# A change to a kernel

A Trainium2 kernel in raw Bass. Each change is traced through the code before it is run; then its result is given, and at the end why.

## The inputs

From the reference program:

~~~python
kernel_name = 'mk_seq_preln_d1_jaxref_r8_752ed8'
~~~

The reference program's inputs, by name, type and shape:

~~~text
L0_attn_x: float32 [8, 512, 128]
L0_attn_W_spec: float32 [128, 128]
L0_attn_W_decay: float32 [128, 64]
L0_attn_b_decay: float32 [64]
L0_attn_freqs: float32 [64]
L0_attn_W_out: float32 [128, 128]
L0_ffn_w_q: float32 [128, 2048]
L0_ffn_bn_gamma: float32 [2048]
L0_ffn_bn_beta: float32 [2048]
L0_ffn_keys: float32 [8, 32, 2, 128]
L0_ffn_down_embed: float32 [1024, 128]
L0_ffn_up_embed: float32 [1024, 128]
~~~

## The kernel

This version passes the check below. Parts that the changes do not touch are left out, as marked.

~~~python
from contextlib import ExitStack
import math
import concourse.bass as bass
from concourse import mybir
ALU = mybir.AluOpType
ACT = mybir.ActivationFunctionType
AX = mybir.AxisListType
F32 = mybir.dt.float32
F16 = mybir.dt.float16
BF16 = mybir.dt.bfloat16
U32 = mybir.dt.uint32
P = 128
D = 128
SEQ = 512
GROUPS = 8
TILES = SEQ // P
NTOK = GROUPS * SEQ
F = 64
H = 8
KD = 128
NK = 32
TOP = 8
HF = 2 * H
BROWS = 64 + HF
LO = 8
CH = TILES * H
COLS = SEQ // 2
EPS = 1e-5
ROUND = 1.5 * 2.0 ** 23
COARSE = 1.5 * 2.0 ** 10
WSCALE = 2.0 ** 14
RC, CC = 8, 2
RS, CS = P // RC, 2 * LO // CC
MID = (LO - 1) / 2.0
PAIRS = [(a, b) for a in range(TOP) for b in range(TOP) if (a + 1) * (b + 1) <= TOP]
NP = len(PAIRS)
SKIP = [(a + 1) * (b + 1) - 1 for a, b in PAIRS]
PLACE = [sum(TOP - k for k in SKIP[:c]) for c in range(NP + 1)]
AROWS = ((0, 1, 8), (1, 2, 4), (2, 4, 2), (4, 8, 1))
def wait(eng, sem, value):
    if isinstance(value, int) and value <= 0:
        return
    eng.wait_ge(sem, value)
class Chain:
    def __init__(self, eng, sem):
        self.eng, self.sem, self.n = eng, sem, 0
    def done(self, ins):
        ins.then_inc(self.sem, 1)
        self.n += 1
        return self.n
    def wait(self, n):
        self.eng.wait_ge(self.sem, n)
    def restart(self):
        if self.n:
# ... lines 55 to 57 left out
def touch(dve, sem, value, cell):
    wait(dve, sem, value)
    dve.memset(cell, 0.0)
def steps(eng, nstages, body):
    first = nstages - 1 + (nstages - 1) % 2
    last = GROUPS - GROUPS % 2
# ... lines 64 to 70 left out
def active(s, lag):
    return not isinstance(s, int) or 0 <= s - lag < GROUPS
def tail(s):
    return isinstance(s, int) and s >= GROUPS
def portions(s):
    return ((0, 1), (1, 2)) if tail(s) else ((0, 2),)
def inputs_first(s):
    return LO // 2 if isinstance(s, int) and s == GROUPS else LO
def build(nc, x, w_spec, w_decay, b_decay, freqs, w_out, w_q, bn_gamma, bn_beta, keys, down, up, out):
    with ExitStack() as whole:
        def sb(name, shape, dt=F32, ctx=whole):
            return ctx.enter_context(nc.sbuf_tensor(name, shape, dt))
        def sem(name):
            return whole.enter_context(nc.semaphore(name))
        banks = [whole.enter_context(nc.psum_tensor(f"bank{i}", [P, 512], F32)) for i in range(8)]
# ... lines 86 to 107 left out
        with ExitStack() as ctx:
# ... lines 109 to 171 left out
            with nc.Block() as block:
                @block.sync
                def _(sp):
                    sp.dma_start(x_sb[:, 0:2 * SEQ].rearrange("p (t d) -> p t d", d=D), xr[:, 0:2 * TILES, :]).then_inc(x_first, 16)
                    for dst, src in ((wspec[:, :], w_spec), (wswap[:, 0:F], w_spec[:, F:2 * F]),
                                     (wswap[:, F:2 * F], w_spec[:, 0:F]), (wout[:, :], w_out),
                                     (woutsw[0:F, :], w_out[F:2 * F, :]), (woutsw[F:P, :], w_out[0:F, :])):
                        sp.dma_start(dst, src).then_inc(w_in, 16)
                    sp.dma_start(x_sb[:, 2 * SEQ:].rearrange("p (t d) -> p t d", d=D), xr[:, 2 * TILES:, :]).then_inc(x_rest, 16)
                    for dst, src in ((gb_sb[0:HF, :], bn_gamma.rearrange("(j k) -> j k", k=KD)),
                                     (gb_sb[HF:2 * HF, :], bn_beta.rearrange("(j k) -> j k", k=KD)),
                                     (keys_sb[:, :, :, :], keys.rearrange("(a h) k p d -> (h k) a p d", a=2)),
                                     (down_sb[:, :, :], down.rearrange("(c l) d -> c l d", l=LO)),
                                     (up_sb[:, :, :], up.rearrange("(c l) d -> c l d", l=LO)),
                                     (wq_sb[:, :], w_q)):
                        sp.dma_start(dst, src).then_inc(w_late, 16)
                TABLE_STEPS = 13
                LATE, LATE_FIRST = 9, 4
                W_FREQ, W_IN, W_LATE = 16 * 2, 16 * 10, 16 * 6
                @block.gpsimd
                def _(pool):
                    pool.memset(half_pow[:, :], -0.5)
                    pool.memset(eps_row[:, :], EPS)
                    pool.iota(pos_t[:, :], pattern=[[1, SEQ]], base=0, channel_multiplier=0,
                              allow_small_or_imprecise_dtypes=True).then_inc(tables, 1)
                    pool.memset(zeros[:, :], 0.0)
                    pool.memset(ones[:, :], 1.0)
                    pool.memset(xn2[:, :, :, D:D + 1], 1.0).then_inc(consts, 1)
                    pool.wait_ge(consts, 1)
                    pool.affine_select(out=ident[:, :], in_=zeros[:, 0:P], compare_op=ALU.not_equal, fill=1.0,
                                       base=0, pattern=[[-1, P]], channel_multiplier=1).then_inc(consts, 1)
                    pool.affine_select(out=ident_w[:, :], in_=zeros[:, 0:P], compare_op=ALU.not_equal, fill=WSCALE,
                                       base=0, pattern=[[-1, P]], channel_multiplier=1)
                    def body(s, q):
                        g, g1, g2, r = s, s - 1, s - 2, 1 - q
                        if active(s, 0):
                            wait(pool, aggr1, g + 1)
                            chain.wait(chain.done(pool.tensor_tensor(ve1[:, q, :], mv1[:, q, :, 1], eps_row[:, :], ALU.add)))
                            pool.tensor_tensor(rs1[:, q, :], ve1[:, q, :], half_pow[:, 0:TILES], ALU.pow).then_inc(rstd1, 1)
                        if active(s, 1):
                            wait(pool, rotated, g1 + 1)
                            wait(pool, scanned, g1 - 1)
                            pool.tensor_tensor(pin[:, r, :], rot1[:, r, :], rot2[:, r, :], ALU.add).then_inc(pin_done, 1)
                        if active(s, 1):
                            if isinstance(s, int) and s == 1:
                                pool.wait_ge(sines, 2)
                            wait(pool, scanned, g1 + 1)
                            wait(pool, out_mm, g1 - 1)
                            pool.tensor_tensor(gcos[:, r, :], state[:, r, :], cosT[:, :], ALU.mult).then_inc(rot_out, 1)
                        if active(s, 2):
                            wait(pool, aggr2, g2 + 1)
                            with_eps = chain.done(pool.tensor_tensor(ve2[:, q, :], mv2[:, q, :, 1], eps_row[:, :], ALU.add))
                            pool.tensor_scalar(nm2[:, q, :], mv2[:, q, :, 0], -1.0, None, ALU.mult)
                            chain.wait(with_eps)
                            chain.wait(chain.done(pool.tensor_tensor(rs2[:, q, :], ve2[:, q, :], half_pow[:, 0:TILES], ALU.pow)))
                            pool.tensor_tensor(sh2[:, q, :], nm2[:, q, :], rs2[:, q, :], ALU.mult).then_inc(rstd2, 1)
                        chain.restart()
                    chain = Chain(pool, pool_chain)
                    steps(pool, 3, body)
                @block.scalar
                def _(act):
                    for dst, src, to in ((freq[0:F, :], freqs.rearrange("(f a) -> f a", a=1), f_in),
                                         (freq[F:P, :], freqs.rearrange("(f a) -> f a", a=1), f_in),
                                         (wdec[:, 0:F], w_decay, w_in), (wdec[:, F:2 * F], w_decay, w_in),
                                         (bdec[0:F, :], b_decay.rearrange("(f a) -> f a", a=1), w_in),
                                         (bdec[F:P, :], b_decay.rearrange("(f a) -> f a", a=1), w_in)):
                        act.dma_start(dst, src).then_inc(to, 16)
                    def late_copies(n0, n1):
                        for n in range(n0, n1):
                            act.wait_ge(late_mm, n + 1)
                            bank = late_p[n % 2]
                            if n < 4:
                                dst, src = wqT[:, 4 * n:4 * n + 4, :], bank[:, :].rearrange("p (j d) -> p j d", d=P)
                            elif n < 6:
                                dst = keysT[:, (n - 4) * H:(n - 3) * H, :]
                                src = bank[:, 0:H * NK].rearrange("p (h k) -> p h k", k=NK)
                            elif n < 8:
                                dst, src = downT[:, 4 * (n - 6):4 * (n - 5), :], bank[:, :].rearrange("p (j d) -> p j d", d=P)
                            else:
                                dst, src = gbT[:, :], bank[:, 0:2 * HF]
                            act.copy(dst, src).then_inc(late_ev, 1)
                    def body(s, q):
                        g, g1, g2, g3, r = s, s - 1, s - 2, s - 3, 1 - q
                        if isinstance(s, int) and s == 1:
                            act.wait_ge(table_step, TABLE_STEPS)
                            act.activation(cosT[:, :], ph[:, 1, :], ACT.Sin, scale=6.2831850).then_inc(sines, 1)
                            act.activation(sinT[:, :], ph[:, 2, :], ACT.Sin, scale=sgn[:, 0:1]).then_inc(sines, 1)
                            act.wait_ge(w_in, W_IN)
                        if active(s, 1):
                            wait(act, decay_mm, g1 + 1)
                            wait(act, scanned, g1 - 1)
                            act.activation(decay[:, r, :], dec_p[:, :], ACT.Sigmoid, bias=bdec[:, 0:1]).then_inc(decay_done, 1)
                        if active(s, 3):
                            wait(act, xn2_psum, g3 + 1)
                            act.copy(xn2T_all[:, bass.ds(g3 * SEQ, SEQ)], tp2[:, :]).then_inc(xn2T_done, 1)
                        if active(s, 0):
                            wait(act, xn1_psum, g + 1)
                            act.copy(xn1T[:, q, :], tp1[:, :]).then_inc(xn1T_done, 1)
                        if isinstance(s, int) and s == GROUPS:
                            late_copies(0, LATE_FIRST)
                        if isinstance(s, int) and s == GROUPS + 1:
                            late_copies(LATE_FIRST, LATE)
                        if active(s, 2) and not (isinstance(s, int) and s >= GROUPS):
                            wait(act, rstd2, g2 + 1)
                            for c in range(TILES):
                                ins = act.activation(xn2[:, q, c, 0:D], x_sb[:, bass.ds(g2 * SEQ + c * P, P)], ACT.Identity,
                                                     scale=rs2[:, q, c:c + 1], bias=sh2[:, q, c:c + 1])
                            ins.then_inc(xn2_done, 1)
                    steps(act, 4, body)
                @block.vector
                def _(dve):
                    done = [0]
                    def then(ins):
                        ins.then_inc(table_step, 1)
                        done[0] += 1
                        dve.wait_ge(table_step, done[0])
                    dve.memset(half_off[0:64, :], MID)
                    dve.memset(half_off[64:P, :], MID + LO)
# ... lines 290 to 309 left out
                    def times_sines(g1, r):
                        wait(dve, out_mm, g1 - 1)
                        wait(dve, scanned, g1 + 1)
                        dve.tensor_tensor(gsin[:, r, :], state[:, r, :], sinT[:, :], ALU.mult).then_inc(rot_out2, 1)
                    def body(s, q):
                        g, g1, g2, r = s, s - 1, s - 2, 1 - q
                        def tile(group, c):
                            return x_sb[:, bass.ds(group * SEQ + c * P, P)]
                        if active(s, 0):
                            if isinstance(s, int):
                                dve.wait_ge(x_first, 16)
                            else:
                                dve.wait_ge(x_rest, 16)
                            for c in range(TILES):
                                ins = dve.bn_stats(st1[:, q, c, :], tile(g, c))
                            chain.wait(chain.done(ins))
                            for c in range(TILES):
                                ins = dve.bn_aggr(mv1[:, q, c, :], st1[:, q, c, :])
                            ins.then_inc(aggr1, 1)
                        if isinstance(s, int) and s == 1:
                            dve.wait_ge(sines, 2)
                        if active(s, 1):
                            wait(dve, spec_mm, g1 + 1)
                            wait(dve, pin_done, g1 - 1)
                            dve.tensor_tensor(rot1[:, r, :], spec_u[:, :], cosT[:, :], ALU.mult)
                            dve.tensor_tensor(rot2[:, r, :], spec_s[:, :], sinT[:, :], ALU.mult).then_inc(rotated, 1)
                        if active(s, 0):
                            wait(dve, rstd1, g + 1)
                            wait(dve, xn1_psum, g - 1)
                            for c in range(TILES):
                                ins = dve.tensor_scalar(xn1[:, q, c * P:(c + 1) * P], tile(g, c), mv1[:, q, c, 0:1],
                                                        rs1[:, q, c:c + 1], ALU.subtract, ALU.mult)
                            ins.then_inc(xn1_done, 1)
                        if isinstance(s, int) and s == 0:
                            rotation_tables()
                        if active(s, 1):
                            wait(dve, pin_done, g1 + 1)
                            wait(dve, decay_done, g1 + 1)
                            wait(dve, rot_out, g1 - 1)
                            dve.tensor_tensor_scan(out=state[:, r, :], data0=decay[:, r, :], data1=pin[:, r, :],
                                                   initial=0.0, op0=ALU.mult, op1=ALU.add).then_inc(scanned, 1)
                        last = isinstance(s, int) and s >= GROUPS
                        if active(s, 1) and last:
                            times_sines(g1, r)
                        if active(s, 2):
                            wait(dve, out_mm, g2 + 1)
                            dve.tensor_tensor(x_sb[:, bass.ds(g2 * SEQ, SEQ)], out_p[:, :],
                                              x_sb[:, bass.ds(g2 * SEQ, SEQ)], ALU.add).then_inc(x1_done, 1)
                            touch(dve, x1_done, g2 + 1, idle[:, 2 * TILES + q:2 * TILES + q + 1])
                            for c in range(TILES):
                                ins = dve.bn_stats(st2[:, q, c, :], tile(g2, c))
                            chain.wait(chain.done(ins))
                            for c in range(TILES):
                                ins = dve.bn_aggr(mv2[:, q, c, :], st2[:, q, c, :])
                            ins.then_inc(aggr2, 1)
                        if active(s, 1) and not last:
                            times_sines(g1, r)
                        if active(s, 2) and last:
                            wait(dve, rstd2, g2 + 1)
                            for c in range(TILES):
                                ins = dve.tensor_scalar(xn2[:, q, c, 0:D], tile(g2, c), rs2[:, q, c:c + 1],
                                                        sh2[:, q, c:c + 1], ALU.mult, ALU.add)
                            ins.then_inc(xn2_done, 1)
                        chain.restart()
# ... lines 374 to 376 left out
                def _(pe):
                    pe.wait_ge(consts, 2)
                    pe.matmul(gram_p[:, 0:P + 1], zeros[:, 0:P], zeros[:, :], start=True, stop=False)
                    def late_transposes(n0, n1):
                        pe.wait_ge(w_late, W_LATE)
                        for n in range(n0, n1):
# ... lines 383 to 391 left out
                            elif n < 8:
                                for j in range(4):
                                    m = pe.transpose(bank[:, j * P:(j + 1) * P], down_sb[:, 4 * (n - 6) + j, :], ident[:, :])
                            else:
                                m = pe.transpose(bank[:, 0:2 * HF], gb_sb[:, :], ident[0:2 * HF, 0:2 * HF])
                            m.then_inc(late_mm, 1)
# ... lines 398 to 413 left out
                    def body(s, q):
                        g, g1, g2, g3, r = s, s - 1, s - 2, s - 3, 1 - q
                        if active(s, 1):
                            if isinstance(s, int) and s == 1:
                                pe.wait_ge(w_in, W_IN)
                            wait(pe, xn1T_done, g1 + 1)
                            wait(pe, rotated, g1)
                            pe.matmul(spec_u[:, :], wspec[:, :], xn1T[:, r, :], start=True, stop=True)
                            pe.matmul(spec_s[:, :], wswap[:, :], xn1T[:, r, :], start=True, stop=True).then_inc(spec_mm, 1)
                            wait(pe, decay_done, g1)
                            pe.matmul(dec_p[:, :], wdec[:, :], xn1T[:, r, :], start=True, stop=True).then_inc(decay_mm, 1)
                        if active(s, 2):
                            state_product(g2, q)
                        if active(s, 3):
                            norm2_products(g3, r)
                        if active(s, 0):
                            wait(pe, xn1_done, g + 1)
                            wait(pe, xn1T_done, g)
                            for c in range(TILES):
                                m = pe.transpose(tp1[:, c * P:(c + 1) * P], xn1[:, q, c * P:(c + 1) * P], ident[:, :])
                            m.then_inc(xn1_psum, 1)
                        if isinstance(s, int) and s == GROUPS:
                            late_transposes(0, LATE_FIRST)
                        if isinstance(s, int) and s == GROUPS + 1:
                            late_transposes(LATE_FIRST, LATE)
                    steps(pe, 4, body)
# ... lines 440 to 444 left out
            KEEP_BUSY = 8
            PER = 3
            SETS = [(b, range(b * PER, min((b + 1) * PER, HF))) for b in range((HF + PER - 1) // PER)]
            with nc.Block() as block:
                @block.sync
                def _(sp):
                    sp.wait_ge(xn2T_done, GROUPS)
                    for q in range(2):
                        sp.dma_start(xs[:, q, :], xn2T_all[:, q * SEQ:(q + 1) * SEQ]).then_inc(xs_in[q], 16)
                @block.vector
                def _(dve):
                    done = [0]
                    def then(ins):
                        ins.then_inc(fold, 1)
                        done[0] += 1
                        dve.wait_ge(fold, done[0])
                    dve.wait_ge(gram_done, 1)
                    then(dve.tensor_scalar(gram[:, :], gram_p[:, 0:P + 1], 1.0 / NTOK, None, ALU.mult))
                    for b, js in SETS:
                        dve.wait_ge(fold_t, b + 1)
                        t = banks[b][:, 0:len(js) * (P + 1)].rearrange("p (j d) -> p j d", d=P + 1)
                        dve.tensor_tensor(prod[:, js[0]:js[-1] + 1, :], t[:, :, 0:P], wqT[:, js[0]:js[-1] + 1, :], ALU.mult)
                        ins = dve.tensor_copy(stat[:, 0, js[0]:js[-1] + 1], t[:, :, P])
                    then(ins)
                    then(dve.tensor_reduce(stat[:, 1, :], prod[:, :, :], AX.X, ALU.add))
                    then(dve.tensor_tensor(stat[:, 2, :], stat[:, 0, :], stat[:, 0, :], ALU.mult))
                    then(dve.tensor_tensor(stat[:, 3, :], stat[:, 1, :], stat[:, 2, :], ALU.subtract))
                    then(dve.tensor_scalar(stat[:, 4, :], stat[:, 3, :], 0.0, EPS, ALU.max, ALU.add))
                    dve.wait_ge(fold_rs, 1)
                    then(dve.tensor_tensor(normA[:, :], stat[:, 5, :], gbT[:, 0:HF], ALU.mult))
                    then(dve.tensor_tensor(stat[:, 6, :], stat[:, 0, :], normA[:, :], ALU.mult))
                    normB3 = normB[:, :].rearrange("p (n j) -> p n j", j=HF)[:, 0:BROWS // HF:2, :]
                    then(dve.tensor_tensor(normB3, gbT[:, HF:2 * HF].unsqueeze(1).to_broadcast([P, 3, HF]),
                                           stat[:, 6, :].unsqueeze(1).to_broadcast([P, 3, HF]), ALU.subtract))
                    then(dve.tensor_tensor(keysA[:, :, :], keysT[:, :, :], normA[:, :].unsqueeze(2).to_broadcast([P, HF, NK]), ALU.mult))
                    assert done[0] == 10
                    dve.wait_ge(fold_b1, 1)
                    then(dve.tensor_tensor(bias[:, 0, :], banks[6][0:BROWS, :], own_block[:, :], ALU.mult))
                    then(dve.tensor_copy(fold_b[:, :], bias[:, 0, :]))
                    then(dve.tensor_tensor(bias[:, 1, :], bias[:, 0, :], fold_b[:, :], ALU.subtract))
                    then(dve.tensor_copy(fold_b[0:64, :], bias[0:64, 1, :]))
                    dve.tensor_tensor(fold_b[0:32, :], bias[0:32, 1, :], fold_b[0:32, :], ALU.subtract).then_inc(fold_ev, 1)
                @block.gpsimd
                def _(pool):
                    pool.memset(ones_b[:, :], 1.0)
                    pool.memset(normB[:, :], 0.0)
                    pool.memset(own_block[:, :], 0.0).then_inc(blocks, 1)
                    own = own_block[:, :].rearrange("p (j k) -> p j k", k=NK)
                    for n in range(3):
                        pool.wait_ge(blocks, n + 1)
                        pool.affine_select(out=own, in_=own, compare_op=ALU.not_equal, fill=1.0, base=-32 * n,
                                           pattern=[[-1, HF], [0, NK]], channel_multiplier=1).then_inc(blocks, 1)
                    pool.memset(low_off[:, :], -MID)
                    pool.memset(round_up[:, :], ROUND)
                    pool.memset(one[:, :], 1.0)
                    for c in range(NP):
                        pool.memset(pair_off[:, c:c + 1], -float(c))
                    for j in range(RC):
                        pool.memset(unrow[:, j:j + 1], -(ROUND + RS * j))
                    pool.wait_ge(fold, 6)
                    pool.tensor_tensor(stat[:, 5, :], stat[:, 4, :], half_pow[:, :], ALU.pow).then_inc(fold_rs, 1)
                @block.tensor
                def _(pe):
                    pe.wait_ge(fold, 1)
                    for b, js in SETS:
                        for k, j in enumerate(js):
                            m = pe.matmul(banks[b][:, k * (P + 1):(k + 1) * (P + 1)], wq_sb[:, j * KD:(j + 1) * KD], gram[:, :],
                                          start=True, stop=True)
                        m.then_inc(fold_t, 1)
                    for n in range(KEEP_BUSY):
                        pe.matmul(banks[7][:, :], ident[:, :], keysT[:, :, :].rearrange("p j k -> p (j k)"), start=True, stop=True)
                    pe.wait_ge(fold, 9)
                    pe.matmul(banks[6][0:BROWS, :], normB[:, :], keysT[:, :, :].rearrange("p j k -> p (j k)"), start=True, stop=True).then_inc(fold_b1, 1)
                    pe.wait_ge(fold, 10)
                    for j in range(HF):
                        m = pe.matmul(banks[5][:, j * NK:(j + 1) * NK], wqT[:, j, :], keysA[:, j, :], start=True, stop=True)
                    m.then_inc(fold_m, 1)
                @block.scalar
                def _(act):
                    act.wait_ge(fold_m, 1)
                    act.copy(fold_M[:, :], banks[5][:, :]).then_inc(fold_ev, 1)
        with ExitStack() as ctx:
            def a(name, shape, dt=F32):
                return sb(name, shape, dt, ctx)
            sim = a("sim", [P, TILES, HF, NK])
            best = a("best", [P, 2, CH, TOP])
            bidx = a("bidx", [P, 2, CH, TOP], U32)
            idx = a("idx", [P, 2, 2, CH, TOP])
            cand = a("cand", [P, CH, NP])
            ecand = a("ecand", [P, CH, NP])
            top = a("top", [P, CH, TOP])
            posu = a("posu", [P, 2, CH, TOP], U32)
            gap = a("gap", [P, 2, CH, TOP])
            ex = a("ex", [P, CH, TOP])
            esum = a("esum", [P, CH])
            einv = a("einv", [P, CH])
            wslot = a("wslot", [P, CH, TOP])
            eslot = a("eslot", [P, CH, TOP])
            took = a("took", [P, PLACE[NP] * CH], F16)
            share = a("share", [P, 3, CH, TOP])
            sl = a("sl", [P, 3, COLS])
            rowid = a("rowid", [P, RC, COLS], F16)
            colid = a("colid", [P, CC, COLS], F16)
            whi = a("whi", [P, COLS], F16)
            wlo = a("wlo", [P, COLS], F16)
            X = a("X", [P, P, COLS], F16)
            Yhi = a("Yhi", [P, 2 * LO, COLS], F16)
            Ylo = a("Ylo", [P, 2 * LO, COLS], F16)
            act_g = a("act_g", [P, LO, SEQ])
            wsb = a("wsb", [P, LO, SEQ])
            simp, gp, wp, slot_p, up_p = banks[0:2], banks[2:4], banks[4:6], banks[6], banks[7]
            out_sent = sem("out_sent")
            sim_mm = [sem(f"sim_mm{c}") for c in range(TILES)]
            sim_ev = [sem(f"sim_ev{c}") for c in range(TILES)]
            g_mm, g_ev, w_mm, w_ev, up_mm = sem("g_mm"), sem("g_ev"), sem("w_mm"), sem("w_ev"), sem("up_mm")
            wg_done, wg_dve = sem("wg_done"), sem("wg_dve")
            axis_top, gap_done, exp_done, w_done = sem("axis_top"), sem("gap_done"), sem("exp_done"), sem("w_done")
            e_done, slots_mm, slots_ev, idx_done = sem("e_done"), sem("slots_mm"), sem("slots_ev"), sem("idx_done")
            took_done, act_chain = sem("took_done"), sem("act_chain")
            built, fin = sem("built"), sem("fin")
            ACT_PAIRS = 8
            def taken(c):
                return took[:, PLACE[c] * CH:PLACE[c + 1] * CH].rearrange("p (m k) -> p m k", m=CH)
            def slot_bank(m0):
                return simp[0] if m0 else slot_p
            TAIL = GROUPS - 2
            DVE_TILES = {TAIL: (0, 1), TAIL + 1: (2, 3)}
            def tail_products(g, c):
                dve_does = c in DVE_TILES[g]
                count = 2 * (g - TAIL) + c % 2 + 1
                return (wg_dve, count) if dve_does else (wg_done, TAIL * TILES + count)
            NB = 8
            TB = COLS // NB
            with nc.Block() as block:
                @block.sync
                def _(sp):
                    def body(s, q):
                        wait(sp, sim_mm[TILES - 1], s - 1)
                        sp.dma_start(xs[:, q, :], xn2T_all[:, bass.ds(s * SEQ, SEQ)]).then_inc(xs_in[q], 16)
                    with sp.Fori(1, GROUPS // 2) as i:
                        for q in range(2):
                            body(i * 2 + q, q)
                    sp.wait_ge(out_sent, 16 * GROUPS)
                @block.tensor
                def _(pe):
# ... lines 590 to 595 left out
                    def model_width(s, g2, tiles):
                        if tiles[0] == 0:
                            wait(pe, fin, g2)
                        for c in tiles:
                            if not tail(s):
                                wait(pe, wg_done, g2 * TILES + c + 1)
                            else:
                                by, count = tail_products(g2, c)
                                pe.wait_ge(by, count)
# ... lines 605 to 611 left out
                    def body(s, q):
                        g, g1, g2 = s, s - 1, s - 2
                        if active(s, 0):
                            pe.wait_ge(xs_in[q], xs_count(s, q))
                            for c in range(TILES):
                                wait(pe, sim_ev[(c + 2) % TILES], g + 1 if c >= 2 else g)
                                pe.matmul(simp[c % 2][:, :], xs[:, q, c * P:(c + 1) * P], fold_M[:, :], start=True, stop=False)
                                pe.matmul(simp[c % 2][:, :], ones_b[:, :], fold_b[:, :], start=False, stop=True).then_inc(sim_mm[c], 1)
                        for m0, m1 in portions(s):
                            if active(s, 2) and m0 == 0:
                                expert_inputs(g2, 0, inputs_first(s))
                            for b in range(m0 * NB // 2, m1 * NB // 2) if active(s, 2) else ():
                                if b == m0 * NB // 2:
                                    wait(pe, built, g2 * 2 + m1)
                                wait(pe, w_ev, g2 * NB + max(b - 1, 0))
                                for t in range(b * TB, (b + 1) * TB):
                                    o = wp[b % 2][:, (t % TB) * 2 * LO:(t % TB + 1) * 2 * LO]
                                    pe.matmul(o, X[:, :, t], Yhi[:, :, t], start=True, stop=False)
                                    m = pe.matmul(o, X[:, :, t], Ylo[:, :, t], start=False, stop=True)
                                m.then_inc(w_mm, 1)
                            if active(s, 2) and m0 == 0:
                                expert_inputs(g2, inputs_first(s), LO)
                            if m0:
                                model_width(s, g2, (0, 1))
                            if active(s, 1):
                                wait(pe, e_done, g1 * 2 + m1)
                                wait(pe, w_done, g1 + 1)
                                wait(pe, slots_ev, g1 * 2)
                                if m0:
                                    pe.wait_ge(sim_ev[2], GROUPS)
                                for m2 in range(m0, m1):
                                    for k, src in enumerate((eslot, wslot)):
                                        m = pe.transpose(slot_bank(m0)[:, (2 * k + m2) * P:(2 * k + m2 + 1) * P],
                                                         src[:, 2 * m2 * H:2 * (m2 + 1) * H, :].rearrange("p c k -> p (c k)"), ident[:, :])
                                m.then_inc(slots_mm, m1 - m0)
                        if active(s, 2):
                            model_width(s, g2, (2, 3) if tail(s) else range(TILES))
                    def xs_count(s, q):
                        return (s - q) * 8 + 16
                    steps(pe, 3, body)
                @block.scalar
                def _(act):
                    chain = Chain(act, act_chain)
                    def activations(g2, l0, l1):
                        for l in range(l0, l1):
                            wait(act, g_mm, g2 * LO + l + 1)
                            act.activation(act_g[:, l, :], gp[l % 2][:, :], ACT.Gelu_apprx_tanh).then_inc(g_ev, 1)
                    def body(s, q):
                        g, g1, g2 = s, s - 1, s - 2
                        if active(s, 0):
                            for c in range(TILES):
                                wait(act, sim_mm[c], g + 1)
                                wait(act, axis_top, g)
                                act.copy(sim[:, c, :, :], simp[c % 2][:, :].rearrange("p (j k) -> p j k", k=NK)).then_inc(sim_ev[c], 1)
                        for m0, m1 in portions(s):
                            if active(s, 2) and m0 == 0:
                                if tail(s) and g2 > TAIL:
                                    for c in range(1, TILES, 2):
                                        by, count = tail_products(g2 - 1, c)
                                        act.wait_ge(by, count)
                                else:
                                    wait(act, wg_done, g2 * TILES)
                                activations(g2, 0, inputs_first(s))
                                wait(act, up_mm, g2)
                            for b in range(m0 * NB // 2, m1 * NB // 2) if active(s, 2) else ():
                                wait(act, w_mm, g2 * NB + b + 1)
                                t0 = (b * TB) % P
                                m2 = b * TB // P
                                dst = wsb[:, :, :].rearrange("p l (m r t) -> p m t r l", m=2, r=2)[:, m2, t0:t0 + TB, :, :]
                                act.copy(dst, wp[b % 2][:, :].rearrange("p (t r l) -> p t r l", r=2, l=LO)).then_inc(w_ev, 1)
                            if active(s, 2) and m0 == 0:
                                activations(g2, inputs_first(s), LO)
                            if active(s, 1):
                                n0, n1 = m0 * P, m1 * P
                                bank = slot_bank(m0)
                                E_, W_ = bank[:, n0:n1], bank[:, COLS + n0:COLS + n1]
                                wait(act, slots_mm, g1 * 2 + m1)
                                wait(act, built, g1 * 2)
                                rounded = chain.done(act.activation(sl[:, 0, n0:n1], E_, ACT.Identity, bias=round_up[:, 0:1], scale=1.0 / LO))
                                act.activation(sl[:, 1, n0:n1], E_, ACT.Identity, bias=half_off[:, 0:1])
                                act.copy(whi[:, n0:n1], W_)
                                act.copy(sl[:, 2, n0:n1], W_)
                                chain.wait(rounded)
                                for j in range(RC):
                                    ins = act.activation(rowid[:, j, n0:n1], sl[:, 0, n0:n1], ACT.Identity, bias=unrow[:, j:j + 1])
                                ins.then_inc(slots_ev, m1 - m0)
                        if active(s, 0):
                            wait(act, axis_top, g + 1)
                            wait(act, e_done, g * 2 - 2)
                            act.activation(idx[:, q, 0, :, :], bidx[:, 0, :, :], ACT.Copy, scale=float(NK))
                            act.activation(idx[:, q, 1, :, :], bidx[:, 1, :, :], ACT.Identity, bias=low_off[:, 0:1]).then_inc(idx_done, 1)
                            wait(act, gap_done, g + 1)
                            wait(act, e_done, g * 2)
                            for c in range(ACT_PAIRS):
                                ins = act.activation(taken(c), posu[:, q, :, SKIP[c]:], ACT.Abs, bias=pair_off[:, c:c + 1])
                            chain.wait(chain.done(ins))
                            o = took[:, 0:PLACE[ACT_PAIRS] * CH]
                            act.activation(o, o, ACT.Relu, bias=one[:, 0:1], scale=-1.0).then_inc(took_done, 1)
                            wait(act, w_done, g)
                            act.activation(ex[:, :, :], gap[:, q, :, :], ACT.Exp).then_inc(exp_done, 1)
                        if active(s, 2):
                            wait(act, up_mm, g2 + 1)
                            act.activation(x_sb[:, bass.ds(g2 * SEQ, SEQ)], up_p[:, :], ACT.Copy, scale=1.0 / WSCALE).then_inc(fin, 1)
                            wait(act, fin, g2 + 1)
                            act.dma_start(out[bass.ds(g2, 1)].rearrange("b (c p) d -> p (b c) d", p=P),
                                          x_sb[:, bass.ds(g2 * SEQ, SEQ)].rearrange("p (c d) -> p c d", d=D)).then_inc(out_sent, 16)
                        chain.restart()
                    steps(act, 3, body)
                @block.gpsimd
                def _(pool):
                    def numbers(g1, r, m0, m1):
                        h = slice(m0 * CH // 2, m1 * CH // 2)
                        nh = h.stop - h.start
                        k = 0
                        for a0, a1, nb in AROWS:
                            n = (a1 - a0) * nb
                            o = ecand[:, h, k:k + n].rearrange("p c (a b) -> p c a b", b=nb)
                            ia = idx[:, r, 0, h, a0:a1].unsqueeze(3).to_broadcast([P, nh, a1 - a0, nb])
                            ib = idx[:, r, 1, h, 0:nb].unsqueeze(2).to_broadcast([P, nh, a1 - a0, nb])
                            ins = pool.tensor_tensor(o, ia, ib, ALU.add)
                            k += n
                        for c in range(ACT_PAIRS, NP):
                            ins = pool.tensor_scalar(taken(c)[:, h], posu[:, r, h, SKIP[c]:], float(c), None, ALU.is_equal)
                        chain.wait(chain.done(ins))
                        wait(pool, slots_mm, g1 * 2)
                        def add(c, shared, added):
                            chain.wait(max(shared, added))
                            return pool.tensor_tensor(eslot[:, h, SKIP[c]:], eslot[:, h, SKIP[c]:], share[:, c % 3, h, SKIP[c]:], ALU.add)
                        before = None
                        for c in range(NP):
                            if c == 0:
                                wait(pool, took_done, g1 + 1)
                            dst = share[:, c % 3, h, SKIP[c]:] if c else eslot[:, h, :]
                            ins = pool.tensor_tensor(dst, taken(c)[:, h], ecand[:, h, c:c + 1].to_broadcast([P, nh, TOP - SKIP[c]]), ALU.mult)
                            shared = chain.done(ins)
                            added = shared if before is None else chain.done(add(c - 1, before, added))
                            before = shared if c else None
                        add(NP - 1, before, added).then_inc(e_done, m1 - m0)
                    def body(s, q):
                        g1, g2, r = s - 1, s - 2, 1 - q
                        if active(s, 1):
                            wait(pool, gap_done, g1 + 1)
                            wait(pool, idx_done, g1 + 1)
                            for m0, m1 in portions(s):
                                numbers(g1, r, m0, m1)
                            chain.restart()
                        if active(s, 2):
                            wait(pool, g_ev, (g2 + 1) * LO)
                            for c in range(TILES):
                                if tail(s) and c in DVE_TILES[g2]:
                                    continue
                                wait(pool, w_ev, g2 * NB + NB // 2 * (c // 2 + 1))
                                w = wsb[:, :, c * P:(c + 1) * P]
                                pool.tensor_tensor(w, w, act_g[:, :, c * P:(c + 1) * P], ALU.mult).then_inc(wg_done, 1)
                    chain = Chain(pool, pool_chain)
                    steps(pool, 3, body)
                @block.vector
                def _(dve):
                    chain = Chain(dve, dve_chain)
                    def one_hots(g2, m0, m1):
                        n = slice(m0 * P, m1 * P)
                        wait(dve, slots_ev, g2 * 2 + m1)
                        column = chain.done(dve.scalar_tensor_tensor(out=colid[:, 0, n], in0=rowid[:, 0, n], scalar=-float(LO),
                                                                     in1=sl[:, 1, n], op0=ALU.mult, op1=ALU.add))
                        wait(dve, w_mm, g2 * NB - NB // 2 * (2 - m1))
                        dve.tensor_tensor(wlo[:, n], sl[:, 2, n], whi[:, n], ALU.subtract)
                        chain.wait(column)
                        columns = chain.done(dve.tensor_scalar(colid[:, 1, n], colid[:, 0, n], float(CS), None, ALU.subtract))
                        Xc = X[:, :, n].rearrange("p (j i) t -> p i j t", j=RC)
                        for i in range(RS):
                            dve.tensor_scalar(Xc[:, i], rowid[:, :, n], float(i), None, ALU.is_equal)
                        chain.wait(columns)
                        Yc = Ylo[:, :, n].rearrange("p (j i) t -> p i j t", j=CC)
                        for i in range(CS):
                            ins = dve.tensor_scalar(Yc[:, i], colid[:, :, n], float(i), None, ALU.is_equal)
                        chain.wait(chain.done(ins))
                        shape = [P, 2 * LO, (m1 - m0) * P]
                        dve.tensor_tensor(Yhi[:, :, n], Ylo[:, :, n], whi[:, n].unsqueeze(1).to_broadcast(shape), ALU.mult)
                        dve.tensor_tensor(Ylo[:, :, n], Ylo[:, :, n], wlo[:, n].unsqueeze(1).to_broadcast(shape),
                                          ALU.mult).then_inc(built, m1 - m0)
                    def products(g2):
                        dve.wait_ge(g_ev, (g2 + 1) * LO)
                        dve.wait_ge(w_ev, g2 * NB + NB // 2 * (DVE_TILES[g2][0] // 2 + 1))
                        for c in DVE_TILES[g2]:
                            w = wsb[:, :, c * P:(c + 1) * P]
                            dve.tensor_tensor(w, w, act_g[:, :, c * P:(c + 1) * P], ALU.mult).then_inc(wg_dve, 1)
                    def body(s, q):
                        g, g1, g2, r = s, s - 1, s - 2, 1 - q
                        for m0, m1 in portions(s) if active(s, 2) else ():
                            one_hots(g2, m0, m1)
                        if active(s, 1):
                            wait(dve, exp_done, g1 + 1)
                            chain.wait(chain.done(dve.tensor_reduce(esum[:, :], ex[:, :, :], AX.X, ALU.add)))
                            chain.wait(chain.done(dve.reciprocal(einv[:, :], esum[:, :])))
                            wait(dve, slots_mm, g1 * 2)
                            dve.scalar_tensor_tensor(out=wslot[:, :, :], in0=ex[:, :, :], scalar=WSCALE,
                                                     in1=einv[:, :].unsqueeze(2).to_broadcast([P, CH, TOP]),
                                                     op0=ALU.mult, op1=ALU.mult).then_inc(w_done, 1)
                        if tail(s):
                            products(g2)
                        if active(s, 0):
                            n = 2 * (TILES + 1)
                            touch(dve, idx_done, g, idle[:, n + q:n + q + 1])
                            touch(dve, e_done, g * 2 - 2, idle[:, n + 2 + q:n + 3 + q])
                            for c in range(TILES):
                                touch(dve, sim_ev[c], g + 1, idle[:, 2 * c + q:2 * c + q + 1])
                                for j in range(HF):
                                    ins = dve.max(best[:, j // H, c * H + j % H, :], sim[:, c, j, :])
                            chain.wait(chain.done(ins))
                            for c in range(TILES):
                                for j in range(HF):
                                    ins = dve.max_index(bidx[:, j // H, c * H + j % H, :], best[:, j // H, c * H + j % H, :], sim[:, c, j, :])
                            ins.then_inc(axis_top, 1)
                            k = 0
                            for a0, a1, nb in AROWS:
                                n = (a1 - a0) * nb
                                ins = dve.tensor_tensor(cand[:, :, k:k + n].rearrange("p c (a b) -> p c a b", b=nb),
                                                        best[:, 0, :, a0:a1].unsqueeze(3).to_broadcast([P, CH, a1 - a0, nb]),
                                                        best[:, 1, :, 0:nb].unsqueeze(2).to_broadcast([P, CH, a1 - a0, nb]), ALU.add)
                                k += n
                            sums = chain.done(ins)
                            chain.wait(sums)
                            for m in range(CH):
                                ins = dve.max(top[:, m, :], cand[:, m, :])
                            chain.wait(chain.done(ins))
                            for m in range(CH):
                                dve.max_index(posu[:, q, m, :], top[:, m, :], cand[:, m, :])
                            wait(dve, exp_done, g - 1)
                            dve.tensor_tensor(gap[:, q, :, :], top[:, :, :], top[:, :, 0:1].to_broadcast([P, CH, TOP]),
                                              ALU.subtract).then_inc(gap_done, 1)
                        chain.restart()
                    steps(dve, 3, body)
_INS = ['L0_attn_x', 'L0_attn_W_spec', 'L0_attn_W_decay', 'L0_attn_b_decay', 'L0_attn_freqs', 'L0_attn_W_out',
        'L0_ffn_w_q', 'L0_ffn_bn_gamma', 'L0_ffn_bn_beta', 'L0_ffn_keys', 'L0_ffn_down_embed', 'L0_ffn_up_embed']
_OUTS = [((GROUPS, SEQ, D), 'float32')]
def kernel(**inputs):
# ... lines 848 to 853 left out
    for name in _INS:
        v = _np.ascontiguousarray(inputs[name])
        arrays[f"in_{name}_dram"] = v
        args.append(nc.dram_tensor(f"in_{name}_dram", v.shape, _mybir.dt.from_np(v.dtype), kind="ExternalInput").ap())
    for i, (shape, dtype) in enumerate(_OUTS):
        dt = _mybir.dt.from_np(_np.dtype(dtype))
        args.append(nc.dram_tensor(f"out_{i}_dram", shape, dt, kind="ExternalOutput").ap())
    build(nc, *args)
    r = _run(nc, [arrays], core_ids=[0])
    got = tuple(r.results[0][f"out_{i}_dram"] for i in range(len(_OUTS)))
    return got[0]
~~~

## The check

Each version is built for the chip and then run in the instruction-level simulator with its race detector on. The run must end, and the outputs must be finite and agree with the reference within bounds. A version can fail by a data race, a semaphore race, a deadlock, NaN or inf, wrong values, a read of memory that it has not written, or a refusal by the build. The simulator fills memory that was never written with NaN and refuses most reads of bytes that still belong to an earlier tile.

## Change 1, to the kernel above

~~~diff
--- before.py
+++ after.py
@@ -560,11 +560,24 @@
             wg_done, wg_dve = sem("wg_done"), sem("wg_dve")
             axis_top, gap_done, exp_done, w_done = sem("axis_top"), sem("gap_done"), sem("exp_done"), sem("w_done")
             e_done, slots_mm, slots_ev, idx_done = sem("e_done"), sem("slots_mm"), sem("slots_ev"), sem("idx_done")
-            took_done, act_chain = sem("took_done"), sem("act_chain")
+            took_done, act_chain, first_numbers = sem("took_done"), sem("act_chain"), sem("first_numbers")
             built, fin = sem("built"), sem("fin")
             ACT_PAIRS = 8
             def taken(c):
                 return took[:, PLACE[c] * CH:PLACE[c + 1] * CH].rearrange("p (m k) -> p m k", m=CH)
+            def pair_numbers(eng, r, h):
+                nh = h.stop - h.start
+                k = 0
+                for a0, a1, nb in AROWS:
+                    n = (a1 - a0) * nb
+                    o = ecand[:, h, k:k + n].rearrange("p c (a b) -> p c a b", b=nb)
+                    ia = idx[:, r, 0, h, a0:a1].unsqueeze(3).to_broadcast([P, nh, a1 - a0, nb])
+                    ib = idx[:, r, 1, h, 0:nb].unsqueeze(2).to_broadcast([P, nh, a1 - a0, nb])
+                    eng.tensor_tensor(o, ia, ib, ALU.add)
+                    k += n
+                for c in range(ACT_PAIRS, NP):
+                    ins = eng.tensor_scalar(taken(c)[:, h], posu[:, r, h, SKIP[c]:], float(c), None, ALU.is_equal)
+                return ins
             def slot_bank(m0):
                 return simp[0] if m0 else slot_p
             TAIL = GROUPS - 2
@@ -652,17 +665,19 @@
                 @block.scalar
                 def _(act):
                     chain = Chain(act, act_chain)
+                    def similarities(g):
+                        for c in range(TILES):
+                            wait(act, sim_mm[c], g + 1)
+                            wait(act, axis_top, g)
+                            act.copy(sim[:, c, :, :], simp[c % 2][:, :].rearrange("p (j k) -> p j k", k=NK)).then_inc(sim_ev[c], 1)
                     def activations(g2, l0, l1):
                         for l in range(l0, l1):
                             wait(act, g_mm, g2 * LO + l + 1)
                             act.activation(act_g[:, l, :], gp[l % 2][:, :], ACT.Gelu_apprx_tanh).then_inc(g_ev, 1)
                     def body(s, q):
                         g, g1, g2 = s, s - 1, s - 2
-                        if active(s, 0):
-                            for c in range(TILES):
-                                wait(act, sim_mm[c], g + 1)
-                                wait(act, axis_top, g)
-                                act.copy(sim[:, c, :, :], simp[c % 2][:, :].rearrange("p (j k) -> p j k", k=NK)).then_inc(sim_ev[c], 1)
+                        if active(s, 0) and not (isinstance(s, int) and s == 1):
+                            similarities(g)
                         for m0, m1 in portions(s):
                             if active(s, 2) and m0 == 0:
                                 if tail(s) and g2 > TAIL:
@@ -700,6 +715,8 @@
                             wait(act, e_done, g * 2 - 2)
                             act.activation(idx[:, q, 0, :, :], bidx[:, 0, :, :], ACT.Copy, scale=float(NK))
                             act.activation(idx[:, q, 1, :, :], bidx[:, 1, :, :], ACT.Identity, bias=low_off[:, 0:1]).then_inc(idx_done, 1)
+                            if isinstance(s, int) and s == 0:
+                                similarities(1)
                             wait(act, gap_done, g + 1)
                             wait(act, e_done, g * 2)
                             for c in range(ACT_PAIRS):
@@ -722,17 +739,10 @@
                     def numbers(g1, r, m0, m1):
                         h = slice(m0 * CH // 2, m1 * CH // 2)
                         nh = h.stop - h.start
-                        k = 0
-                        for a0, a1, nb in AROWS:
-                            n = (a1 - a0) * nb
-                            o = ecand[:, h, k:k + n].rearrange("p c (a b) -> p c a b", b=nb)
-                            ia = idx[:, r, 0, h, a0:a1].unsqueeze(3).to_broadcast([P, nh, a1 - a0, nb])
-                            ib = idx[:, r, 1, h, 0:nb].unsqueeze(2).to_broadcast([P, nh, a1 - a0, nb])
-                            ins = pool.tensor_tensor(o, ia, ib, ALU.add)
-                            k += n
-                        for c in range(ACT_PAIRS, NP):
-                            ins = pool.tensor_scalar(taken(c)[:, h], posu[:, r, h, SKIP[c]:], float(c), None, ALU.is_equal)
-                        chain.wait(chain.done(ins))
+                        if isinstance(g1, int) and g1 == 0:
+                            pool.wait_ge(first_numbers, 1)
+                        else:
+                            chain.wait(chain.done(pair_numbers(pool, r, h)))
                         wait(pool, slots_mm, g1 * 2)
                         def add(c, shared, added):
                             chain.wait(max(shared, added))
@@ -789,6 +799,14 @@
                         dve.tensor_tensor(Yhi[:, :, n], Ylo[:, :, n], whi[:, n].unsqueeze(1).to_broadcast(shape), ALU.mult)
                         dve.tensor_tensor(Ylo[:, :, n], Ylo[:, :, n], wlo[:, n].unsqueeze(1).to_broadcast(shape),
                                           ALU.mult).then_inc(built, m1 - m0)
+                    def softmax(g1):
+                        wait(dve, exp_done, g1 + 1)
+                        chain.wait(chain.done(dve.tensor_reduce(esum[:, :], ex[:, :, :], AX.X, ALU.add)))
+                        chain.wait(chain.done(dve.reciprocal(einv[:, :], esum[:, :])))
+                        wait(dve, slots_mm, g1 * 2)
+                        dve.scalar_tensor_tensor(out=wslot[:, :, :], in0=ex[:, :, :], scalar=WSCALE,
+                                                 in1=einv[:, :].unsqueeze(2).to_broadcast([P, CH, TOP]),
+                                                 op0=ALU.mult, op1=ALU.mult).then_inc(w_done, 1)
                     def products(g2):
                         dve.wait_ge(g_ev, (g2 + 1) * LO)
                         dve.wait_ge(w_ev, g2 * NB + NB // 2 * (DVE_TILES[g2][0] // 2 + 1))
@@ -799,14 +817,13 @@
                         g, g1, g2, r = s, s - 1, s - 2, 1 - q
                         for m0, m1 in portions(s) if active(s, 2) else ():
                             one_hots(g2, m0, m1)
-                        if active(s, 1):
-                            wait(dve, exp_done, g1 + 1)
-                            chain.wait(chain.done(dve.tensor_reduce(esum[:, :], ex[:, :, :], AX.X, ALU.add)))
-                            chain.wait(chain.done(dve.reciprocal(einv[:, :], esum[:, :])))
-                            wait(dve, slots_mm, g1 * 2)
-                            dve.scalar_tensor_tensor(out=wslot[:, :, :], in0=ex[:, :, :], scalar=WSCALE,
-                                                     in1=einv[:, :].unsqueeze(2).to_broadcast([P, CH, TOP]),
-                                                     op0=ALU.mult, op1=ALU.mult).then_inc(w_done, 1)
+                        early = isinstance(s, int) and s == 1
+                        if active(s, 1) and not early:
+                            softmax(g1)
+                        if early:
+                            dve.wait_ge(idx_done, 1)
+                            dve.wait_ge(gap_done, 1)
+                            pair_numbers(dve, r, slice(0, CH)).then_inc(first_numbers, 1)
                         if tail(s):
                             products(g2)
                         if active(s, 0):
@@ -817,7 +834,10 @@
                                 touch(dve, sim_ev[c], g + 1, idle[:, 2 * c + q:2 * c + q + 1])
                                 for j in range(HF):
                                     ins = dve.max(best[:, j // H, c * H + j % H, :], sim[:, c, j, :])
-                            chain.wait(chain.done(ins))
+                            top_done = chain.done(ins)
+                            if early:
+                                softmax(g1)
+                            chain.wait(top_done)
                             for c in range(TILES):
                                 for j in range(HF):
                                     ins = dve.max_index(bidx[:, j // H, c * H + j % H, :], best[:, j // H, c * H + j % H, :], sim[:, c, j, :])
~~~

### Trace

1. The hunks, in order.
- Hunk 1: adds semaphore `first_numbers` and helper `pair_numbers(eng, r, h)`, which writes `ecand` and `taken(8..19)` and reads `idx[:, r]` and `posu[:, r]`.
- Hunk 2: ACT's copies from `simp` to `sim` become `similarities(g)`, skipped at integer s = 1.
- Hunk 3: `similarities(1)` is emitted in ACT's s = 0 body, between the `idx_done` increment and the wait on `gap_done`.
- Hunk 4: Pool `numbers` waits on `first_numbers` for g1 = 0, otherwise calls the helper and chains it.
- Hunk 5: the DVE softmax becomes `softmax(g1)`.
- Hunk 6: at s = 1 DVE does not start with softmax; it waits on `idx_done` and `gap_done` and runs `pair_numbers(dve, 1 - q = 0, slice(0, 32))`.
- Hunk 7: at s = 1 softmax sits between the `max` loop and `chain.wait(top_done)`.

2. Loop shape. For three stages `first` = 2 and `last` = 8. The rest of `steps` is left out. The printed conditions (`isinstance(s, int) and s == 1`, `Fori(1, GROUPS // 2)` on SP) agree with integer s = 0, 1, a register loop over 2..7, and integer 8, 9. The passing code's Pool `isinstance(s, int) and s == 1` relies on the same split. In Pool at s = 1, g1 = 0 is an int, so the Pool skip and the DVE replacement meet on the same group. In the register loop g1 is not an int, so Pool computes. At s = 8, g1 = 7 and Pool computes each half. Exactly one engine prepares each group.

3. Helper contents. NP: a = 0 gives 8 pairs, a = 1 gives 4, a = 2 and 3 give 2 each, a = 4..7 give 1 each, total 20. AROWS fill 8 + 4 + 4 + 4 = 20 columns of `ecand`. `portions(1)` is ((0, 2),), so Pool's h is slice(0, 32), the same range that DVE fills. `nh` stays defined in `numbers` for the multiply's broadcast.

4. Are the operands legal on DVE? The add uses [P, 32, a, b] views with broadcasts, the shape DVE already uses for `cand`. The compare reads U32 `posu` in SBUF with an immediate and writes F16. The Trainium skill's vector page says that integers are converted to fp32, exact below 2^24; the values are 0..7. The F16 results 0 and 1 are exact. All operands are SBUF.

5. Who writes what the DVE helper reads? `idx[:, 0]` is written by ACT at s = 0, whose second activation increments `idx_done` to 1; `dve.wait_ge(idx_done, 1)` covers both, ACT being strict FIFO. `posu[:, 0]` is written by DVE's own `max_index` at s = 0. A same-engine read after write needs a semaphore, by the Trainium skill's DRAIN warning. `dve.wait_ge(gap_done, 1)` waits for the later `gap` instruction on the same in-order queue, and that edge is also the one ACT and Pool use for `posu`. Closed.

6. Who writes what Pool reads for g1 = 0? `ecand` and `taken(8..19)` come from DVE; the final tensor_scalar carries `first_numbers`, and `pool.wait_ge(first_numbers, 1)` precedes the first multiply. `taken(0..7)` comes from ACT under `took_done` 1. ACT's Relu covers `took[:, 0:PLACE[8] * CH]` and DVE begins at `PLACE[8] * CH`, so the concurrent writes touch no common element.

7. Is anything overwritten while DVE reads or writes early? `idx[:, 0]` is next written at s = 2 after `e_done` >= 2. Pool raises `e_done` to 2 only after it passed `first_numbers`. ACT's idx writes at s = 1 go to slot 1. `posu[:, 0]` is next written by DVE itself at s = 2, behind many chain waits. `ecand` and `taken(8..)` are next written by Pool at s = 2, after its own wait on `first_numbers`, which orders write after write. ACT's took writes at s = 1 wait for `e_done` >= 2. No gap found.

8. Pool's chain without the first `done`. With n = 0: c = 0 gives shared 1, added 1, before None. c = 1 gives shared 2, added 2, before 2. c = 2 issues the multiply as 3, then `add(1, 2, 2)` waits for 2 and is 4. c = 3 multiplies as 5, then waits max(3, 4) = 4. All values are relative, one lower than before, so every dependency is kept. The body of `restart` is left out; it starts with `if self.n:`, and n is nonzero here.

9. `similarities(1)` on ACT at s = 0. It reads `simp` after `sim_mm[c]` >= 2. It overwrites `sim` after `axis_top` >= 1, which the last group 0 `max_index` on `sim` raises; the later s = 0 DVE work reads `best` and `cand`, not `sim`. PE at s = 1 begins with these matmuls: c = 0 waits `sim_ev[2]` >= 1, c = 1 waits `sim_ev[3]` >= 1, c = 2 waits `sim_ev[0]` >= 2, c = 3 waits `sim_ev[1]` >= 2. ACT supplies the last two through its copies of c = 0 and c = 1. `xs_in[1]` >= `xs_count(1, 1)` = 16 is met by the preceding block's load. PE has no e_done or w_done wait before them. At s = 1 the copies are not repeated, so `sim_ev[c]` is 2 when s = 2 copies and makes it 3.

10. Could the moved softmax close a cycle? DVE at s = 1 needs idx_done 1, gap_done 1, then `sim_ev[c]` >= 2 for the maxes, then `exp_done` >= 1.
- `sim_ev` at 2 comes from ACT's s = 0 body, before ACT stands at `slots_mm` >= 2 in s = 1. Had the copies stayed at their old place the order would also hold.
- ACT's s = 0 remainder needs `gap_done` 1, raised by DVE at s = 0, whose wait on exp_done is -1 and vanishes. Then took and exp finish; `w_done` >= 0 vanishes.
- DVE softmax raises w_done to 1. Pool raises e_done to 2 from took_done and first_numbers. PE transposes, raising slots_mm to 2, and ACT proceeds at s = 1 to `axis_top` >= 2, which needs only DVE.
Every wait points to earlier work; no cycle appears.

11. DVE chain at s = 1. `top_done` = 1, the reduce is 2 with a wait for 2, the reciprocal is 3 with a wait for 3, then `chain.wait(1)` is already met. Because the queue is in order, 2 cannot arrive with the max outstanding. `max_index` for g = 1 then reads a complete `best`. The `ex` buffer read by softmax is rewritten by ACT's s = 1 Exp only after `w_done` >= 1. `wslot` has no earlier reader, and PE waits `w_done` >= 1 before reading it.

12. WAR on DVE's own scratch. The maxes at s = 1 overwrite `best`, which `cand` sums of s = 0 read; the new `gap_done` wait stands in front of them and covers all of s = 0. `bidx` for g = 1 is written after `idx_done` >= 1, so ACT's reads are done.

13. Semaphore soundness. `first_numbers` gets one increment, on one engine, and has one waiter, with no clear. `idx_done` and `gap_done` each keep a single producer and are never lowered in the printed code. Later rounds (s = 4: sims in their old place; s = 8, 9: no group active at lag 0, Pool halves prepared by Pool) are as before. One more semaphore fits.

14. Weighing. No certain or possible fault was found. The riskiest new access is DVE writing `ecand` and `taken(8..19)` that Pool multiplies, closed by `pool.wait_ge(first_numbers, 1)`; next is ACT's early overwrite of `sim`, closed by `wait(act, axis_top, g)` with g = 1. The residual risk lies in the unseen bodies of `steps` and `restart`. The forecast is a pass.

Verdict before the run: it passes the check (chance of passing: 95 in 100).

### Result

The version passed the check.

## Why change 1 passed

A near version failed with a data race:

~~~text
RaceCondition: Single-core race (core 0)
READ(posu) without proper synchronization with prior op WRITE(posu) which is DVE instruction #430, but this READ is only synchronized with DVE instructions through #429.
Prior Instruction I-4744 : DVE MaxIndex wait:S[dve_chain]>=3 out=[dt.uint32@posu_set:[[512, 128], [1, 8]]] in=[dt.float32@top_set:[[256, 128], [1, 8]], dt.float32@cand_set:[[640, 128], [1, 20]]] 
[cut]
~~~

From that version to this one:

~~~diff
--- before.py
+++ after.py
@@ -823,4 +823,5 @@
                         if early:
                             dve.wait_ge(idx_done, 1)
+                            dve.wait_ge(gap_done, 1)
                             pair_numbers(dve, r, slice(0, CH)).then_inc(first_numbers, 1)
                         if tail(s):
~~~

The change moves the first group's number preparation from Pool to DVE. The easiest break is `pair_numbers` reading `posu[:, 0]`, which DVE itself wrote at s = 0. Pool was protected there by `wait(pool, gap_done, g1 + 1)`; a move onto the writing engine makes that wait look redundant. It is not. `dve.wait_ge(idx_done, 1)` does not cover `posu`: ACT raises `idx_done` after `axis_top`, and `axis_top` precedes the `posu` writes. `dve.wait_ge(gap_done, 1)` covers them, because `gap` follows every `dve.max_index(posu[:, q, m, :], ...)` on the same in-order queue and carries the increment.

The near version lacks only that line. Its message names a READ of `posu` against DVE instruction #430, a MaxIndex that waits for `dve_chain` >= 3. That is the s = 0 chain value after the `top` maxima. The read was synchronized only through #429, so what was known complete stopped short of the `posu` write. The reading instruction is cut off; it is likely the helper's `eng.tensor_scalar(taken(c)...)`.

The deciding rule is in the message, and the Trainium skill's vector page agrees: the drain between Vector instructions does not make a same-engine read after write safe without a semaphore. On Pool's side, `pool.wait_ge(first_numbers, 1)` orders its multiplies after DVE's writes.

On a chip. No chip run of this version is shown, and a pass in the simulator leaves that open.

The trace in hindsight. The forecast was right. Step 5 decided it: it named the same-engine read of `posu` and closed it with `dve.wait_ge(gap_done, 1)`, the very line the near version lacks. Step 14 nevertheless ranked `ecand` and `taken` as the riskiest access; the near run shows `posu` breaking.

Step 4 is false in one place: "the values are 0..7". `posu` holds positions among the 20 candidates, 0 to 19, and the helper compares it with 8 to 19. These are still exact in fp32, so its conclusion stands.

Step 2 rested on the left-out body of `steps`, and step 8 partly on that of `restart`. The pass settles for the simulator the doubts about a cycle, the chain numbering and the early `sim` copies. Step 10's remark on copies left at their old place was not run.

To carry over. When work that reads a buffer moves onto the engine that wrote it, keep a semaphore wait that covers that write, and check that the semaphore is raised after that write and not after an earlier one such as `axis_top`.
